# A change to a kernel

A Trainium2 kernel in raw Bass. Each change is traced through the code before it is run; then its result is given, and at the end why.

## The inputs

From the reference program:

~~~python
kernel_name = 'mk_decoder_postln_d1_seqx_r8_bb5d4b'
~~~

The reference program's inputs, by name, type and shape:

~~~text
x: float32 [32, 64, 512]
ctx_4096: float32 [32, 64, 512]
L0_attn_Win: float32 [64, 512]
L0_attn_bin: float32 [64]
L0_attn_ln1_w: float32 [4, 64]
L0_attn_ln1_b: float32 [4, 64]
L0_attn_phz_re: float32 [4, 64]
L0_attn_phz_im: float32 [4, 64]
L0_attn_lc_re: float32 [4, 64]
L0_attn_lc_im: float32 [4, 64]
L0_attn_sc_lin: float32 [4, 64]
L0_attn_ln2_w: float32 [4, 64]
L0_attn_ln2_b: float32 [4, 64]
L0_attn_W1: float32 [4, 256, 64]
L0_attn_b1: float32 [4, 256]
L0_attn_W2: float32 [4, 64, 256]
L0_attn_b2: float32 [4, 64]
L0_attn_lnl_w: float32 [64]
L0_attn_lnl_b: float32 [64]
L0_attn_Wout: float32 [512, 64]
L0_attn_bout: float32 [512]
L0_ffn_weight: float32 [512, 512]
L0_ffn_bias: float32 [512]
~~~

## The kernel

This version passes the check below. Parts that the changes do not touch are left out, as marked.

~~~python
from contextlib import ExitStack
import concourse.bass as bass
import numpy as np
from concourse import mybir
ALU = mybir.AluOpType
ACT = mybir.ActivationFunctionType
AX_X = mybir.AxisListType.X
F32 = mybir.dt.float32
BF16 = mybir.dt.bfloat16
I32 = mybir.dt.int32
P = 128
NB = 32
L = 64
V = 512
D = 64
F = 256
DEPTH = 4
EPS = 1e-5
ROWS = NB * L
PAIRS = ROWS // P
HC = ROWS // 2
SEQ = HC // L
N = 512
VC = V // P
BLK = 32
NBLK = V // BLK
TOP = 8
NG = VC * 2
FIRST = 6
LAG = 4
WROW = PAIRS - VC
TINY = 2.0 ** -100
MAGIC = 1.5 * 2.0 ** 22
SELECTED = -3.0e38
PICKED = -2.9e38
(CY_A, CY_B, CY_N, XQ_B, XW_A, XW_B, XW_N, IC_A, IC_B, OI_A, OI_B, OI_N, IDENT, CENTER, MEAN) = range(15)
NMAT = 15
def correlation_matrices():
    t = np.arange(L, dtype=np.float64)
    def forms(w):
        yr, yi = np.cos(np.outer(w, t)), -np.sin(np.outer(w, t))
        y = np.stack([yr, yr + yi, yi - yr], 1).reshape(-1, L)
        x = np.stack([yr + yi, yr, yi], 1).reshape(-1, L)
        c, s = 2 / L * np.cos(np.outer(w, t)), 2 / L * np.sin(np.outer(w, t))
        corr = np.stack([c - s, s, c], 1).reshape(-1, L)
        back = np.stack([c + s, -s, c], 1).reshape(-1, L)
        return y, x, corr, back
    one, alt, zero = np.ones((1, L)), (-1.0) ** t[None], np.zeros((1, L))
    last = np.eye(L)[L - 1:]
# ... lines 50 to 59 left out
    def into(a, b):
        m = np.zeros((P, P))
        m[:L, :L], m[L:, L:] = a.T, b.T
        return m
    def rest(c, n):
        m = np.zeros((P, P))
        for s in range(2):
            m[s * L:(s + 1) * L, s * 32:(s + 1) * 32] = c.T
            m[s * L:(s + 1) * L, 64 + s * 32:96 + s * 32] = n.T
        return m
# ... lines 70 to 77 left out
(LN1_W, LN1_B, LN2_W, LN2_B, B2, B1_0, B1_1, PHZ_RE, PHZ_IM, LC_RE, LC_IM, SCL) = range(12)
NVEC = 12
BIN, LNL_W, LNL_B = (NVEC * DEPTH + k for k in range(3))
NCOLS = NVEC * DEPTH + 3
T_COS, T_SIN, T_COSG, T_SING, T_R, T_INIT = (k * L for k in range(6))
T_VEC = T_INIT + 2
T_LEN = T_VEC + 7
CTX_RING = 4
SLOTS = 2 * DEPTH
class Chain:
    def __init__(self, eng, sem):
        self.eng, self.sem, self.base, self.n, self.start = eng, sem, 0, 0, 0
    def __call__(self, ins):
        ins.then_inc(self.sem, 1)
        self.n += 1
        return self.base + self.n
    def wait(self, mark):
        self.eng.wait_ge(self.sem, mark)
    def then_wait(self, ins):
        self.wait(self(ins))
    def enter(self, turn, per):
        self.start += self.n
        self.base, self.n, self.per = self.start + per * turn, 0, per
    def leave(self, turns):
        assert self.n == self.per, (self.n, self.per)
        self.start += self.per * turns
        self.base, self.n = self.start, 0
def build(nc, xT, x, ctx_in, consts_in, winT, w1T, w2T, woutT, cols, wq_in, rows, out):
    with ExitStack() as stack:
        def sb(name, shape, dt=F32):
            return stack.enter_context(nc.sbuf_tensor(name, shape, dt))
        def sem(name):
            return stack.enter_context(nc.semaphore(name))
        ps = stack.enter_context(nc.psum_tensor("ps", [P, 8 * N], F32))
        def bank(b):
            return ps[:, b * N:(b + 1) * N]
        ctxf = sb("ctxf", [P, PAIRS * 3 * N])
        X = sb("X", [P, PAIRS * N])
        big = sb("big", [P, 16 * N])
        H = sb("H", [P, HC])
# ... lines 118 to 129 left out
        cur = sb("cur", [P, T_LEN])
        curm = sb("curm", [P, 7])
        bc = sb("bc", [P, 1 + 8 + VC])
        sm = sb("sm", [P, 24 * DEPTH])
        eps = sb("eps", [P, 1])
        hnc = sb("hnc", [P, 2 * P])
        lnv = sb("lnv", [P, 3 * 2 * 8])
        m8 = sb("m8", [P, 2 * NG * TOP])
        g8 = sb("g8", [P, NG * TOP])
        den = sb("den", [P, 2 * NG])
        qs = sb("qs", [P, 2 * 2 * NBLK])
        qa = sb("qa", [P, NBLK])
        xq = sb("xq", [P, V], BF16)
        xqT = ctx_ring[:, 0:N // 2].bitcast(BF16)
        pw = ctxf[:, (3 * PAIRS - 1) * N:3 * PAIRS * N]
        def piece(k, n=1):
            return big[:, k * N:(k + n) * N]
        hid = [piece(q) for q in range(4)]
        hid_last = [piece(4 + q) for q in range(4)]
        V1, V2, U1, U2 = (piece(4 + k) for k in range(4))
        SQ, RS, XN = ([piece(8 + 2 * k + c) for c in range(2)] for k in range(3))
        VB, MB = piece(14), piece(15)
        VB1 = [bank(0), bank(4)]
        HB = [bank(b) for b in (4, 5, 2, 0)]
        HB_LAST = [bank(b) for b in (4, 7, 4, 7)]
        XC = [bank(3), bank(1)]
        PQ = piece(0, 2)
        CR = [piece(2 + k) for k in range(2)]
        CRR, G, WM, WN, WT = (piece(4 + k) for k in range(5))
        PW = [piece(9 + k) for k in range(3)]
        JUNK = piece(12)
        def mat(k):
            return consts[:, k * P:(k + 1) * P]
        s_cols, s_consts, s_mats, s_win_in, s_w2_in, s_wout_in, s_rows, s_x, s_xlate, s_wq_in, s_wl = (
# ... lines 164 to 167 left out
        s_dve, s_actc, s_pool = sem("s_dve"), sem("s_actc"), sem("s_pool")
        s_passed = sem("s_passed")
        (s_zero, s_eps, s_mag, s_tanh, s_winc, s_bc, s_idb, s_winmm, s_h, s_sq1, s_var1, s_rs1, s_xn1, s_silu, s_h2,
         s_xc, s_sq2, s_var2, s_rs2, s_xn2, s_w2c, s_hidmm, s_act, s_mlp, s_cform, s_fe, s_hn) = (
            sem(n) for n in ("s_zero", "s_eps", "s_mag", "s_tanh", "s_winc", "s_bc", "s_idb", "s_winmm", "s_h",
                             "s_sq1", "s_var1", "s_rs1", "s_xn1", "s_silu", "s_h2", "s_xc", "s_sq2", "s_var2",
                             "s_rs2", "s_xn2", "s_w2c", "s_hidmm", "s_act", "s_mlp", "s_cform", "s_fe", "s_hn"))
        s_amax, s_scaled, s_magic, s_rnd, s_qd, s_qt, s_qe = (
            [sem(f"{n}_{k}") for k in "wx"]
            for n in ("s_amax", "s_scaled", "s_magic", "s_rnd", "s_qd", "s_qt", "s_qe"))
# ... lines 178 to 185 left out
        def pair_rows(t, k, g):
            return t[bass.ts(k + g * (PAIRS // 2), P), :]
        def row(n):
            return X[:, bass.ts(n, N)]
        def slot_loop(eng, slot, chain=None, per=0):
            slot(0, 0, 0, "layer", False)
            slot(1, 0, 1, "layer", True)
            with eng.Fori(1, DEPTH) as l:
                if chain:
                    chain.enter(l - 1, per)
                for s in range(2):
                    slot(2 * l + s, l, s, "layer", True)
            if chain:
                chain.leave(DEPTH - 1)
            slot(SLOTS, DEPTH, 0, "last", True)
            slot(SLOTS + 1, DEPTH, 1, "last", False)
        def stage_loop(eng, step, chain=None, per=0):
            for n in range(1, FIRST):
                step(n, n, n % 2, n // 2)
            with eng.Fori(FIRST // 2, PAIRS // 2) as k:
                if chain:
                    chain.enter(k - FIRST // 2, per)
                for g in range(2):
                    step(None, 2 * k + g, g, k)
            if chain:
                chain.leave((PAIRS - FIRST) // 2)
            for n in range(PAIRS, PAIRS + LAG):
                step(n, n, n % 2, n // 2)
        def runs(at, lag):
            return at is None or lag <= at < PAIRS + lag
        def later(at, lag):
            return at is None or lag < at < PAIRS + lag
        assert FIRST > LAG + 1 - 1 and FIRST % 2 == 0 and PAIRS % 2 == 0
        block = stack.enter_context(nc.Block())
        @block.sync
        def _(sp):
            sp.dma_start(raw[:, :], cols).then_inc(s_cols, 16)
            sp.dma_start(win_sb[:, :].rearrange("p (c d) -> p c d", c=VC),
                         winT.rearrange("(c p) d -> p c d", p=P)).then_inc(s_win_in, 16)
            sp.dma_start(consts[:, IDENT * P:], consts_in[:, IDENT * P:]).then_inc(s_mats, 16)
            for cc in range(2):
                for g in range(2):
                    k = 2 * cc + g
                    sp.dma_start(piece(4 * k, 4).rearrange("p (c r) -> p c r", c=VC),
                                 xT.rearrange("(c p) r -> p c r", p=P)[:, :, g * HC + cc * N:g * HC + (cc + 1) * N]
                                 ).then_inc(s_xt[k], 16)
            sp.dma_start(consts[:, 0:IDENT * P], consts_in[:, 0:IDENT * P]).then_inc(s_consts, 16)
            for r in range(2):
                sp.dma_start(ctx_ring[:, r * N:(r + 1) * N], pair_rows(ctx_in, r // 2, r % 2)).then_inc(s_ctx[r], 16)
            sp.dma_start(w2_all[:, :].rearrange("p (l d) -> p l d", d=D),
                         w2T.rearrange("(l p) d -> p l d", p=P)).then_inc(s_w2_in, 16)
            sp.wait_ge(s_zero, 2)
            def layer_weights(l):
                for g in range(2):
                    sp.dma_start(w1z[g * D:(g + 1) * D, g * F:(g + 1) * F],
                                 w1T[bass.ts(l, D), :]).then_inc(s_wl, 16)
            layer_weights(0)
            sp.dma_start(X[:, WROW * N:].rearrange("p (t k) -> p t k", t=VC),
                         wq_in.rearrange("(t p) k -> p t k", p=P)).then_inc(s_wq_in, 16)
            for r in range(2, 4):
                sp.dma_start(ctx_ring[:, r * N:(r + 1) * N], pair_rows(ctx_in, r // 2, r % 2)).then_inc(s_ctx[r], 16)
            for g in range(2):
                sp.dma_start(woz[g * D:(g + 1) * D, g * V:(g + 1) * V], woutT).then_inc(s_wout_in, 16)
            sp.dma_start(rows_sb[:, :], rows.partition_broadcast(P)).then_inc(s_rows, 16)
            def load_x(k0, k1, s):
                for g in range(2):
                    sp.dma_start(X[:, :].rearrange("p (k g c) -> p k g c", g=2, c=V)[:, k0:k1, g, :],
                                 x[g * HC + k0 * P:g * HC + k1 * P, :].rearrange("(k p) c -> p k c", p=P)
                                 ).then_inc(s, 16)
            load_x(0, WROW // 2, s_x)
            with sp.Fori(1, DEPTH) as l:
                for r in range(CTX_RING):
                    sp.wait_ge(s_cform, 3 * (CTX_RING * l + r + 1 - CTX_RING))
                    sp.dma_start(ctx_ring[:, r * N:(r + 1) * N],
                                 pair_rows(ctx_in, 2 * l + r // 2, r % 2)).then_inc(s_ctx[r], 16)
                sp.wait_ge(s_mlp, 2 * l)
                layer_weights(l)
            sp.wait_ge(s_qt[0], VC)
            load_x(WROW // 2, PAIRS // 2, s_xlate)
            with sp.Fori(0, PAIRS // 2) as k:
                for g in range(2):
                    sp.wait_ge(s_ln[2], 2 * k + g + 1)
                    sp.dma_start(pair_rows(out, k, g), row(2 * k + g)).then_inc(s_store, 16)
            sp.wait_ge(s_store, 16 * PAIRS)
        @block.tensor
        def _(pe):
# ... lines 272 to 278 left out
            for cc in range(2):
                for g in range(2):
                    pe.wait_ge(s_xt[2 * cc + g], 16)
                for c in range(VC):
                    for g in range(2):
                        last = mm(ps[g * D:(g + 1) * D, cc * N:(cc + 1) * N], win_sb[:, c * D:(c + 1) * D],
                                  piece(4 * (2 * cc + g) + c), start=(c == 0), stop=(c == VC - 1))
                last.then_inc(s_winmm, 1)
            pe.wait_ge(s_consts, 16)
            pe.wait_ge(s_idb, 1)
            def y_stage(at, n, u):
                if at == 0:
                    pe.wait_ge(s_wout_in, 32)
                    pe.wait_ge(s_rs1, SLOTS + 1)
                pe.wait_ge(s_hnc, n + 1)
                if later(at, 0):
                    pe.wait_ge(s_sum[0], n)
                mm(bank(0), hnc[:, u * P:(u + 1) * P], woz[:, u * V:(u + 1) * V], start=True, stop=True
                   ).then_inc(s_y, 1)
            def q_stage(at, n):
                pe.wait_ge(s_ln[0], n + 1)
                for b, w in enumerate((XW_A, XQ_B)):
                    if runs(at, 2):
                        pe.wait_ge(s_pw, 3 * n - 4 + b)
                    mm(bank(5 + b), mat(w), row(n), start=True, stop=True).then_inc(s_q, 1)
            def corr_stage(at, n):
                pe.wait_ge(s_pq, 2 * n + 2)
                if later(at, 0):
                    pe.wait_ge(s_ce, n)
                for j in range(VC):
                    for b, w in ((0, IC_A), (1, IC_B)):
                        last = mm(ps[:, 2 * N + j * P:2 * N + (j + 1) * P],
                                  PQ[:, b * N + j * P:b * N + (j + 1) * P], mat(w), start=(b == 0), stop=(b == 1))
                last.then_inc(s_c, 1)
            def slot(m, l, s, first, second):
                def context(*tiles):
                    if first == "layer":
                        for t in tiles:
                            r = 2 * s + t // 3
                            if t % 3 == 0:
                                pe.wait_ge(s_ctx[r], 16 * l + 16)
                            if not (isinstance(m, int) and m == 0 and t < 2):
                                pe.wait_ge(s_fe, 6 * m + t - 1)
                            mm(bank(6 + t % 2), mat((CY_A, CY_B, CY_N)[t % 3]), ctx_ring[:, r * N:(r + 1) * N],
                               start=True, stop=True).then_inc(s_cform, 1)
                o = 1 - s
                early = first == "last" and s == 0
                hb, hs = (HB_LAST, hid_last) if early else (HB, hid)
                if second:
                    pe.wait_ge(s_h2, m)
                    if not (isinstance(m, int) and m < 2):
                        pe.wait_ge(s_h, m)
                    mm(XC[o], mat(CENTER), H[:, o * N:(o + 1) * N], start=True, stop=False,
                       skip_group_check=True).then_inc(s_xc, 1)
                if first:
                    pe.wait_ge(s_sq1, m + 1)
                    mm(VB1[first == "last" and s == 1], mat(MEAN), SQ[s],
                       start=True, stop=True).then_inc(s_var1, 1)
                context(0)
                if second:
                    pe.wait_ge(s_sq2, m)
                    mm(bank(2), mat(MEAN), SQ[o], start=True, stop=True).then_inc(s_var2, 1)
                context(1, 2)
                if early:
                    y_stage(0, 0, 0)
                if second and s == 1:
                    pe.wait_ge(s_wl, 32 * l + 32)
                for q in range(4):
                    if second:
                        if q == 0:
                            pe.wait_ge(s_xn2, m)
                        if early and q == 2:
                            q_stage(0, 0)
                        if early and q >= 2:
                            pe.wait_ge(s_act, 4 * m + q - 5)
                        mm(hb[q], w1z[:, q * P:(q + 1) * P], XN[o], start=True, stop=True).then_inc(s_hidmm, 1)
                context(3)
                context(4)
                if first == "layer" and s == 1:
                    transposes(0, l + 1, bank(4))
                if second:
                    pe.wait_ge(s_act, 4 * m)
                    pe.wait_ge(s_w2c, l + 1 if s == 1 else l)
                    for j in range(2):
                        for g in range(2):
                            last = mm(XC[o][g * D:(g + 1) * D, :], w2c[:, j * D:(j + 1) * D], hs[2 * g + j],
                                      start=False, stop=(j == 1), skip_group_check=True)
                    last.then_inc(s_mlp, 1)
                context(5)
                if early:
                    pe.wait_ge(s_rs2, m)
                    corr_stage(0, 0)
            def transposes(which, count, to):
                pe.wait_ge(s_qd[which], count)
                dst = to.bitcast(BF16)
                for c in range(VC):
                    last = nc.tensor.transpose(dst[:, c * P:(c + 1) * P], xq[:, c * P:(c + 1) * P], ident_bf[:, :])
                last.then_inc(s_qt[which], 1)
            slot_loop(pe, slot)
            pe.wait_ge(s_qe[0], VC)
            pe.wait_ge(s_hn, 2)
            def step(at, n, u, k):
                if runs(at, 0):
                    y_stage(at, n, u)
                if runs(at, 4):
                    if runs(at, 2):
                        pe.wait_ge(s_wte, n - 1)
                    transposes(1, n - 3, bank(3))
                if runs(at, 2):
                    if later(at, 2):
                        pe.wait_ge(s_sum[1], n - 2)
                    for b, w in enumerate((OI_A, OI_B, OI_N)):
                        pe.wait_ge(s_pw, 3 * n - 5 + b)
                        last = mm(bank(4), mat(w), PW[b], start=(b == 0), stop=(b == 2))
                    last.then_inc(s_o, 1)
                if runs(at, 4):
                    pe.wait_ge(s_qe[1], n - 3)
                    if later(at, 4):
                        pe.wait_ge(s_sum[2], n - 4)
                    for c in range(VC):
                        last = mm(bank(1), xqT[:, c * P:(c + 1) * P], wqT[:, c * V:(c + 1) * V],
                                  start=(c == 0), stop=(c == VC - 1))
                    last.then_inc(s_f, 1)
                if runs(at, 0):
                    q_stage(at, n)
                if runs(at, 1):
                    pe.wait_ge(s_wn, n)
                    for j in range(VC):
                        last = nc.tensor.transpose(ps[:, 3 * N + j * P:3 * N + (j + 1) * P],
                                                   WN[:, j * P:(j + 1) * P], mat(IDENT))
                    last.then_inc(s_wt, 1)
                if runs(at, 0):
                    corr_stage(at, n)
                if runs(at, 1):
                    pe.wait_ge(s_wte, n)
                    for b, w, to in ((0, XW_A, 7), (1, XW_B, 5), (2, XW_N, 6)):
                        if b == 0 and later(at, 1):
                            pe.wait_ge(s_pw, 3 * n - 5)
                        mm(bank(to), mat(w), WT, start=True, stop=True).then_inc(s_w, 1)
            stage_loop(pe, step)
        @block.scalar
        def _(act):
            a = nc.scalar.activation
            nc.scalar.preload_act_table_set("silu_and_others")
            act.wait_ge(s_mag, 1)
            a(sm[:, 4 * DEPTH:5 * DEPTH], sm[:, 3 * DEPTH:4 * DEPTH], ACT.Sqrt).then_inc(s_tanh, 1)
            act.wait_ge(s_mag, 2)
            a(sm[:, 16 * DEPTH:17 * DEPTH], sm[:, 15 * DEPTH:16 * DEPTH], ACT.Tanh).then_inc(s_tanh, 1)
            act.wait_ge(s_eps, 1)
            act.wait_ge(s_winmm, 2)
            chain = Chain(act, s_actc)
            def statistics(k, par, m):
                st = lnv[:, (2 * k + par) * 8:(2 * k + par + 1) * 8]
                act.wait_ge(s_sum[k], m + 1)
                chain.then_wait(nc.scalar.mul(st[:, 1:2], st[:, 0:1], -1.0 / V))
                act.sem_inc(s_passed, 1)
                chain.then_wait(a(JUNK, row(m), ACT.Square, bias=st[:, 1:2], accum_out=st[:, 2:3]))
                chain.then_wait(a(st[:, 3:4], st[:, 2:3], ACT.Ln, bias=eps[:, :], scale=1.0 / V))
                return a(st[:, 4:5], st[:, 3:4], ACT.Exp, scale=-0.5)
            def slot(m, l, s, first, second):
                o = 1 - s
                early = first == "last" and s == 0
                hb, hs = (HB_LAST, hid_last) if early else (HB, hid)
                def context(*tiles):
                    if first == "layer":
                        for t in tiles:
                            act.wait_ge(s_cform, 6 * m + t + 1)
                            act.sem_inc(s_passed, 1)
                            a(ctxf[:, bass.ts(6 * m + t, N)], bank(6 + t % 2), ACT.Copy).then_inc(s_fe, 1)
                if first:
                    act.wait_ge(s_h, m + 1)
                    a(SQ[s], H[:, s * N:(s + 1) * N], ACT.Square).then_inc(s_sq1, 1)
                if second:
                    act.wait_ge(s_xc, m)
                    a(SQ[o], XC[o], ACT.Square).then_inc(s_sq2, 1)
                    if first == "layer" or s == 0:
                        act.wait_ge(s_cform, 6 * m)
                        act.sem_inc(s_passed, 1)
                        a(ctxf[:, bass.ts(6 * m - 1, N)], bank(7), ACT.Copy).then_inc(s_fe, 1)
                if first:
                    act.wait_ge(s_var1, m + 1)
                    chain.then_wait(a(RS[s], VB1[first == "last" and s == 1], ACT.Ln, bias=eps[:, :]))
                    a(RS[s], RS[s], ACT.Exp, scale=-0.5).then_inc(s_rs1, 1)
                context(0)
                if second:
                    act.wait_ge(s_var2, m)
                    chain.then_wait(a(RS[o], bank(2), ACT.Ln, bias=eps[:, :]))
                    a(RS[o], RS[o], ACT.Exp, scale=-0.5).then_inc(s_rs2, 1)
                if early:
                    statistics(0, 0, 0).then_inc(s_rstd[0], 1)
                if first == "layer" or second:
                    nc.scalar.preload_act_table_set("silu_and_others")
                if first == "layer":
                    act.wait_ge(s_xn1, m + 1)
                    a(SQ[s], XN[s], ACT.Silu, bias=cur[:, T_VEC + LN1_B:T_VEC + LN1_B + 1],
                      scale=cur[:, T_VEC + LN1_W:T_VEC + LN1_W + 1]).then_inc(s_silu, 1)
                for q in range(4):
                    if second:
                        act.wait_ge(s_hidmm, 4 * m + q - 3)
                        a(hs[q], hb[q], ACT.Silu, bias=curm[:, B1_0 + q % 2:B1_0 + q % 2 + 1]
                          ).then_inc(s_act, 1)
                    if q == 1 or q == 2:
                        context(q)
                if first == "layer" or second:
                    nc.scalar.preload_act_table_set("natural_log_exp_and_others")
                context(3)
                if first == "layer" and s == 1:
                    act.wait_ge(s_qt[0], l + 1)
                    act.sem_inc(s_passed, 1)
                    a(wqT[:, :].rearrange("p (c n) -> p c n", c=VC)[:, :, bass.ts(l, P)],
                      bank(4).bitcast(BF16)[:, 0:V].rearrange("p (c n) -> p c n", c=VC), ACT.Copy
                      ).then_inc(s_qe[0], 1)
                context(4)
                if first == "last" and s == 1:
                    corr_out(0, 0)
            def corr_out(n, u):
                act.wait_ge(s_c, n + 1)
                a(CR[u], bank(2), ACT.Copy).then_inc(s_ce, 1)
            nc.scalar.preload_act_table_set("natural_log_exp_and_others")
            slot_loop(act, slot, chain, 4)
            def step(at, n, u, k):
                v = 1 - u
                if runs(at, 1):
                    act.wait_ge(s_d, 2 * n)
                    a(g8[:, :], g8[:, :], ACT.Exp).then_inc(s_g, 1)
                    a(G, G, ACT.Exp).then_inc(s_g, 1)
                if runs(at, 0):
                    statistics(0, u, n).then_inc(s_rstd[0], 1)
                if runs(at, 4):
                    act.wait_ge(s_qt[1], n - 3)
                    a(xqT, bank(3).bitcast(BF16)[:, 0:V], ACT.Copy).then_inc(s_qe[1], 1)
                if runs(at, 2):
                    statistics(1, u, n - 2).then_inc(s_rstd[1], 1)
                if runs(at, 1):
                    act.wait_ge(s_wt, n)
                    a(WT, bank(3), ACT.Copy).then_inc(s_wte, 1)
                if runs(at, 4):
                    st = lnv[:, (4 + u) * 8:(5 + u) * 8]
                    chain.then_wait(statistics(2, u, n - 4))
                    chain.then_wait(a(st[:, 5:6], st[:, 1:2], ACT.Copy, scale=st[:, 4:5]))
                    act.sem_inc(s_passed, 1)
                    a(row(n - 4), row(n - 4), ACT.Identity, bias=st[:, 5:6], scale=st[:, 4:5]).then_inc(s_ln[2], 1)
                if runs(at, 0):
                    corr_out(n, u)
            stage_loop(act, step, chain, 22)
        @block.gpsimd
        def _(pool):
            g_ = nc.gpsimd
            chain = Chain(pool, s_pool)
            g_.memset(woz[:, :], 0.0).then_inc(s_zero, 1)
            def blocks(ap):
                return ap.rearrange("p (b k) -> p b k", k=BLK)
            def scaled(which, src, par, count):
                pool.wait_ge(s_amax[which], count)
                g_.tensor_tensor(blocks(VB), blocks(src), qs[:, (2 * par + 1) * NBLK:(2 * par + 2) * NBLK]
                                 .unsqueeze(2).broadcast_to([P, NBLK, BLK]), ALU.mult).then_inc(s_scaled[which], 1)
            def rounded(which, count):
                pool.wait_ge(s_magic[which], count)
                chain.then_wait(g_.tensor_tensor(VB, VB, MB, ALU.add))
                g_.tensor_tensor(VB, VB, MB, ALU.subtract).then_inc(s_rnd[which], 1)
            def add_bout(n0, n1, s):
                xs = X[:, n0 * N:n1 * N].rearrange("p (n c) -> p n c", c=V)
                g_.tensor_tensor(xs, xs, rows_sb[:, 0:V].unsqueeze(1).broadcast_to([P, n1 - n0, V]), ALU.add
                                 ).then_inc(s, 1)
            def slot(m, l, s, first, second):
                if first == "layer":
                    if s == 0:
                        if not (isinstance(m, int) and m == 0):
                            pool.wait_ge(s_qd[0], l)
                        scaled(0, X[:, bass.ds(WROW * N + l * N, N)], 0, l + 1)
                    else:
                        rounded(0, l + 1)
            pool.wait_ge(s_wq_in, 16)
            pool.wait_ge(s_winmm, 2)
            slot_loop(pool, slot, chain, 1)
            pool.wait_ge(s_x, 32)
            pool.wait_ge(s_rows, 16)
            for n in range(0, WROW, 4):
                add_bout(n, n + 4, s_xb)
            pool.wait_ge(s_hn, 1)
            for n in range(2):
                g_.tensor_copy(hnc[:, n * P:(n + 1) * P], H[:, 0:P]).then_inc(s_hnc, 1)
            def step(at, n, u, k):
                v = 1 - u
                if at == 2:
                    pool.wait_ge(s_hn, 2)
                if runs(at, 0) and at != 1:
                    if later(at, 1):
                        pool.wait_ge(s_y, n - 1)
                    pool.sem_inc(s_passed, 1)
                    g_.tensor_copy(hnc[:, u * P:(u + 1) * P], H[:, bass.ts(k, P)]).then_inc(s_hnc, 1)
                if runs(at, 1):
                    pool.wait_ge(s_m8, n)
                    top = m8[:, v * NG * TOP:(v + 1) * NG * TOP].rearrange("p (g k) -> p g k", k=TOP)
                    g_.tensor_tensor(g8[:, :].rearrange("p (g k) -> p g k", k=TOP), top,
                                     top[:, :, 0:1].broadcast_to([P, NG, TOP]), ALU.subtract).then_inc(s_d, 1)
                    g_.tensor_tensor(G.rearrange("p (g k) -> p g k", k=L), CR[v].rearrange("p (g k) -> p g k", k=L),
                                     top[:, :, 0:1].broadcast_to([P, NG, L]), ALU.subtract).then_inc(s_d, 1)
                if runs(at, 3):
                    if later(at, 3):
                        pool.wait_ge(s_qd[1], n - 3)
                    scaled(1, row(n - 3), v, n - 2)
                if runs(at, 1):
                    if later(at, 1):
                        pool.wait_ge(s_wt, n - 1)
                    pool.wait_ge(s_wm, n)
                    pool.wait_ge(s_rden, n)
                    g_.tensor_tensor(WN.rearrange("p (g k) -> p g k", k=L), WM.rearrange("p (g k) -> p g k", k=L),
                                     den[:, NG:2 * NG].unsqueeze(2).broadcast_to([P, NG, L]), ALU.mult
                                     ).then_inc(s_wn, 1)
                if runs(at, 3):
                    rounded(1, n - 2)
                    g_.tensor_tensor(row(n - 3), row(n - 3), rows_sb[:, V:2 * V], ALU.add).then_inc(s_x2b, 1)
                if at == 2:
                    pool.wait_ge(s_xlate, 32)
                    add_bout(WROW, PAIRS, s_xblate)
            stage_loop(pool, step, chain, 2)
        @block.vector
        def _(dve):
            v_ = nc.vector
            tt, ts, stt = v_.tensor_tensor, v_.tensor_scalar, v_.scalar_tensor_tensor
            v_.memset(w1z[:, :], 0.0).then_inc(s_zero, 1)
            v_.memset(eps[:, :], EPS).then_inc(s_eps, 1)
            ch = Chain(dve, s_dve)
            do = ch.then_wait
            def vec(k):
                return raw[:, k * DEPTH:(k + 1) * DEPTH]
            def s_(k):
                return sm[:, k * DEPTH:(k + 1) * DEPTH]
            TB = tab[:, :].rearrange("p (l t) -> p l t", l=DEPTH)
            def tb(at, n=1):
                return TB[:, :, at:at + n]
            def col(ap):
                return ap.unsqueeze(2)
# ... lines 613 to 616 left out
            do(ts(s_(2), s_(0), 0.0, None, ALU.is_equal))
            tt(s_(3), s_(0), s_(2), ALU.add).then_inc(s_mag, 1)
            dve.wait_ge(s_win_in, 16)
            wv = win_sb[:, :].rearrange("p (c d) -> p c d", c=VC)
            do(v_.tensor_reduce(bc[:, 9:9 + VC], wv, AX_X, ALU.add))
            do(ts(bc[:, 9:9 + VC], bc[:, 9:9 + VC], 1.0 / D, None, ALU.mult))
            tt(wv, wv, bc[:, 9:9 + VC].unsqueeze(2).broadcast_to([P, VC, D]), ALU.subtract).then_inc(s_winc, 1)
            dve.wait_ge(s_tanh, 1)
            do(v_.reciprocal(s_(5), s_(4)))
# ... lines 626 to 673 left out
            for cc in range(2):
                dve.wait_ge(s_winmm, cc + 1)
                ts(H[:, cc * N:(cc + 1) * N], bank(cc), bc[:, 0:1], None, ALU.add).then_inc(s_h, 1)
            dve.wait_ge(s_w2_in, 16)
            w2v = w2_all[:, :].rearrange("p (l d) -> p l d", d=D)
# ... lines 679 to 681 left out
            dve.wait_ge(s_mats, 16)
            v_.tensor_copy(ident_bf[:, :], mat(IDENT)).then_inc(s_idb, 1)
            dve.wait_ge(s_wq_in, 16)
            def blocks(ap):
                return ap.rearrange("p (b k) -> p b k", k=BLK)
            def exponents(dst, src):
                return ts(dst.bitcast(I32), src.bitcast(I32), 0x7F800000, None, ALU.bitwise_and)
            def scales(which, src, par):
                sc = qs[:, 2 * par * NBLK:(2 * par + 1) * NBLK]
                do(v_.tensor_reduce(qa[:, :], blocks(src), AX_X, ALU.max,
                                       apply_absolute_value=True))
                do(exponents(qa[:, :], qa[:, :]))
                do(ts(sc, qa[:, :], TINY, 0.25, ALU.max, ALU.mult))
                v_.reciprocal(qs[:, (2 * par + 1) * NBLK:(2 * par + 2) * NBLK], sc).then_inc(s_amax[which], 1)
            def magic(which, count):
                dve.wait_ge(s_scaled[which], count)
                do(ts(VB, VB, 6.0, -6.0, ALU.min, ALU.max))
                do(exponents(MB, VB))
                ts(MB, MB, 1.0, MAGIC, ALU.max, ALU.mult).then_inc(s_magic[which], 1)
            def quantised(which, par, count):
                dve.wait_ge(s_rnd[which], count)
                tt(blocks(xq[:, :]), blocks(VB), qs[:, 2 * par * NBLK:(2 * par + 1) * NBLK].unsqueeze(2)
                   .broadcast_to([P, NBLK, BLK]), ALU.mult).then_inc(s_qd[which], 1)
            def seqs(ap):
                return ap.rearrange("p (s t) -> p s t", t=L)
            def table(at):
                return cur[:, at:at + L].unsqueeze(1).broadcast_to([P, SEQ // 2, L])
            def normalise(k, par, m):
                st = lnv[:, (2 * k + par) * 8:(2 * k + par + 1) * 8]
                dve.wait_ge(s_rstd[k], m + 1)
                ts(row(m), row(m), st[:, 1:2], st[:, 4:5], ALU.add, ALU.mult).then_inc(s_ln[k], 1)
            def residual(k, par, m, b):
                st = lnv[:, (2 * k + par) * 8:(2 * k + par + 1) * 8]
                stt(row(m), bank(b), 0.0, row(m), ALU.add, ALU.add, accum_out=st[:, 0:1]).then_inc(s_sum[k], 1)
            def pair_forms(n, b):
                dve.wait_ge(s_q, 2 * n + b + 1)
                tt(PQ[:, b * N:(b + 1) * N], bank(5 + b), ctxf[:, bass.ds(n * 3 * N + b * N, N)], ALU.mult
                   ).then_inc(s_pq, 1)
            def largest(n, u):
                dve.wait_ge(s_ce, n + 1)
                dve.sem_inc(s_passed, 1)
                top = m8[:, u * NG * TOP:(u + 1) * NG * TOP]
                for g in range(NG):
                    last = v_.max(top[:, g * TOP:(g + 1) * TOP], CR[u][:, g * L:(g + 1) * L])
                last.then_inc(s_m8, 1)
            def slot(m, l, s, first, second):
                o = 1 - s
                h, ho = H[:, s * N:(s + 1) * N], H[:, o * N:(o + 1) * N]
                early = first == "last" and s == 0
                if first == "layer" and s == 0:
                    if not (isinstance(m, int) and m == 0):
                        dve.wait_ge(s_h2, m)
                    ch(v_.tensor_copy(cur[:, :], tab[:, bass.ts(l, T_LEN)]))
                    scales(0, X[:, bass.ds(WROW * N + l * N, N)], 0)
                if first == "layer" and s == 1:
                    if not (isinstance(m, int) and m == 1):
                        dve.wait_ge(s_h, m + 1)
                    ch(v_.tensor_copy(curm[:, :], tab[:, bass.ds(l * T_LEN + T_VEC, 7)]))
                    do(v_.tensor_copy(w2c[:, :], w2_all[:, bass.ts(l, 2 * D)]))
                    dve.sem_inc(s_w2c, 1)
                    magic(0, l + 1)
                if first == "layer":
                    dve.wait_ge(s_rs1, m + 1)
                    tt(XN[s], h, RS[s], ALU.mult).then_inc(s_xn1, 1)
                if first == "last":
                    dve.wait_ge(s_rs1, m + 1)
                    do(tt(h, h, RS[s], ALU.mult))
                    ts(h, h, raw[:, LNL_W:LNL_W + 1], raw[:, LNL_B:LNL_B + 1], ALU.mult, ALU.add).then_inc(s_hn, 1)
                if second:
                    dve.wait_ge(s_rs2, m)
                    do(tt(XN[o], XC[o], RS[o], ALU.mult))
                    ts(XN[o], XN[o], curm[:, LN2_W:LN2_W + 1], curm[:, LN2_B:LN2_B + 1], ALU.mult, ALU.add
                       ).then_inc(s_xn2, 1)
                if early:
                    dve.wait_ge(s_xb, 1)
                    dve.wait_ge(s_y, 1)
                    residual(0, 0, 0, 0)
                    normalise(0, 0, 0)
                    pair_forms(0, 0)
                    pair_forms(0, 1)
                if first == "layer":
                    rf = RS[s]
                    dve.wait_ge(s_xn1, m + 1)
                    ch(v_.tensor_copy(seqs(rf), table(T_R)))
                    if s == 1:
                        quantised(0, 0, l + 1)
                    dve.wait_ge(s_silu, m + 1)
                    v1 = ch(tt(seqs(V1), seqs(SQ[s]), table(T_COS), ALU.mult))
                    v2 = ch(tt(seqs(V2), seqs(SQ[s]), table(T_SIN), ALU.mult))
                    ch.wait(v1)
                    v1 = ch(ts(seqs(V1)[:, :, 0:1], seqs(V1)[:, :, 0:1], cur[:, T_INIT:T_INIT + 1], None, ALU.add))
                    ch.wait(v2)
                    v2 = ch(ts(seqs(V2)[:, :, 0:1], seqs(V2)[:, :, 0:1], cur[:, T_INIT + 1:T_INIT + 2], None,
                               ALU.add))
                    ch.wait(v1)
                    u1 = ch(v_.tensor_tensor_scan(U1, rf, V1, 0.0, ALU.mult, ALU.add))
                    ch.wait(v2)
                    u2 = ch(v_.tensor_tensor_scan(U2, rf, V2, 0.0, ALU.mult, ALU.add))
                    ch.wait(u1)
                    u1 = ch(tt(seqs(U1), seqs(U1), table(T_COSG), ALU.mult))
                    ch.wait(u2)
                    u2 = ch(tt(seqs(U2), seqs(U2), table(T_SING), ALU.mult))
                    ch.wait(u1)
                    do(tt(h, h, U1, ALU.add))
                    tt(h, h, U2, ALU.add).then_inc(s_h2, 1)
                if second:
                    dve.wait_ge(s_mlp, m)
                    ts(ho, XC[o], curm[:, B2:B2 + 1], None, ALU.add).then_inc(s_h, 1)
            slot_loop(dve, slot, ch, 30)
            largest(0, 0)
            def step(at, n, u, k):
                v = 1 - u
                def weight_forms(m, b, to):
                    dve.wait_ge(s_w, 3 * m + b + 1)
                    tt(PW[b], bank(to), ctxf[:, bass.ds(m * 3 * N + b * N, N)], ALU.mult).then_inc(s_pw, 1)
                if at is not None and at % 4 == 0 and at < WROW:
                    dve.wait_ge(s_xb, at // 4 + 1)
                if at == FIRST - 1:
                    dve.wait_ge(s_xb, WROW // 4)
                    dve.wait_ge(s_xblate, 1)
                if runs(at, 2):
                    weight_forms(n - 2, 1, 5)
                    weight_forms(n - 2, 2, 6)
                if runs(at, 0):
                    dve.wait_ge(s_y, n + 1)
                    residual(0, u, n, 0)
                if runs(at, 1):
                    top = m8[:, v * NG * TOP:(v + 1) * NG * TOP]
                    dve.wait_ge(s_m8, n)
                    dve.sem_inc(s_passed, 1)
                    for g in range(NG):
                        last = v_.match_replace(CRR[:, g * L:(g + 1) * L], top[:, g * TOP:(g + 1) * TOP],
                                                CR[v][:, g * L:(g + 1) * L], SELECTED)
                    last.then_inc(s_mr, 1)
                    dve.wait_ge(s_g, 2 * n)
                    do(v_.tensor_reduce(den[:, 0:NG], g8[:, :].rearrange("p (g k) -> p g k", k=TOP), AX_X, ALU.add))
                    v_.reciprocal(den[:, NG:2 * NG], den[:, 0:NG]).then_inc(s_rden, 1)
                    dve.wait_ge(s_mr, n)
                    if later(at, 1):
                        dve.wait_ge(s_wn, n - 1)
                    stt(WM, CRR, PICKED, G, ALU.is_lt, ALU.mult).then_inc(s_wm, 1)
                if runs(at, 0):
                    normalise(0, u, n)
                if runs(at, 2):
                    dve.wait_ge(s_o, n - 1)
                    residual(1, u, n - 2, 4)
                if runs(at, 3):
                    magic(1, n - 2)
                if runs(at, 0):
                    pair_forms(n, 0)
                if runs(at, 4):
                    dve.wait_ge(s_f, n - 3)
                    dve.wait_ge(s_x2b, n - 3)
                    residual(2, u, n - 4, 1)
                if runs(at, 0):
                    pair_forms(n, 1)
                if runs(at, 2):
                    normalise(1, u, n - 2)
                    dve.wait_ge(s_ln[1], n - 1)
                    dve.sem_inc(s_passed, 1)
                    scales(1, row(n - 2), u)
                if runs(at, 3):
                    quantised(1, v, n - 2)
                if runs(at, 0):
                    largest(n, u)
                if runs(at, 1):
                    weight_forms(n - 1, 0, 7)
            stage_loop(dve, step, ch, 12)
def kernel(**inputs):
    import numpy as _np
    import concourse.bacc as _bacc
    from concourse import mybir as _mybir
    from concourse.bass_utils import run_bass_kernel_spmd as _run
    v = {k: _np.asarray(a) for k, a in inputs.items()}
    flat = v["x"].reshape(ROWS, V)
    def by_channel(name):
        a = v["L0_attn_" + name]
        return _np.tile(a.reshape(-1, D).T, (2, 1))
    b1 = v["L0_attn_b1"].reshape(DEPTH, 2, P)
    cols = _np.concatenate(
        [by_channel(n) for n in ("ln1_w", "ln1_b", "ln2_w", "ln2_b", "b2")] + [b1[:, 0].T, b1[:, 1].T]
        + [by_channel(n) for n in ("phz_re", "phz_im", "lc_re", "lc_im", "sc_lin", "bin", "lnl_w", "lnl_b")], 1)
    arrays = {
        "xT": flat.T,
        "x": flat,
        "ctx": v["ctx_4096"].reshape(ROWS, V),
        "consts": correlation_matrices(),
        "winT": v["L0_attn_Win"].T,
        "w1T": v["L0_attn_W1"].transpose(0, 2, 1).reshape(DEPTH * D, F),
        "w2T": v["L0_attn_W2"].transpose(0, 2, 1).reshape(DEPTH * F, D),
        "woutT": v["L0_attn_Wout"].T,
        "cols": cols,
        "wq": v["L0_ffn_weight"],
        "rows": _np.concatenate([v["L0_attn_bout"], v["L0_ffn_bias"]]),
    }
    arrays = {f"in_{k}_dram": _np.ascontiguousarray(a) for k, a in arrays.items()}
    nc = _bacc.Bacc("TRN2", target_bir_lowering=False, num_devices=1)
    args = [nc.dram_tensor(k, a.shape, _mybir.dt.from_np(a.dtype), kind="ExternalInput").ap()
            for k, a in arrays.items()]
    out = nc.dram_tensor("out_0_dram", (ROWS, V), F32, kind="ExternalOutput").ap()
    build(nc, *args, out)
    r = _run(nc, [arrays], core_ids=[0])
    return r.results[0]["out_0_dram"].reshape(NB, L, V)
~~~

## The check

Each version is built for the chip and then run in the instruction-level simulator with its race detector on. The run must end, and the outputs must be finite and agree with the reference within bounds. A version can fail by a data race, a semaphore race, a deadlock, NaN or inf, wrong values, a read of memory that it has not written, or a refusal by the build. The simulator fills memory that was never written with NaN and refuses most reads of bytes that still belong to an earlier tile. The race detector takes semaphore waits and drains, with what follows from them, as order. Queue order serves between TensorE's matmuls and transposes, except in the row-tile case below; on another engine it does not order a compute instruction's write after an earlier compute instruction's read, whatever the distance. It also counts as data races, when nothing orders them, two engines on one PSUM bank and 32-partition quadrant, reads included; two matmuls from different row tiles of one tiling mode into one bank and quadrant; and two Pool instructions in which different Q7 cores both read or both write the same 16 partitions, the cores being counted from each operand's start partition. A wait on an engine's compute instruction covers its earlier compute instructions. Most reads of SBUF or PSUM bytes last written under another tensor's name are refused, padding included.

## Change 1, to the kernel above

~~~diff
--- before.py
+++ after.py
@@ -145,11 +145,11 @@
         def piece(k, n=1):
             return big[:, k * N:(k + n) * N]
         hid = [piece(q) for q in range(4)]
-        hid_last = [piece(4 + q) for q in range(4)]
+        hid_last = [piece(k) for k in (8, 10, 14, 15)]
         V1, V2, U1, U2 = (piece(4 + k) for k in range(4))
+        SQ_LAST, RS_LAST = piece(13), piece(14)
         SQ, RS, XN = ([piece(8 + 2 * k + c) for c in range(2)] for k in range(3))
         VB, MB = piece(14), piece(15)
-        VB1 = [bank(0), bank(4)]
         HB = [bank(b) for b in (4, 5, 2, 0)]
         HB_LAST = [bank(b) for b in (4, 7, 4, 7)]
         XC = [bank(3), bank(1)]
@@ -198,9 +198,10 @@
             if chain:
                 chain.leave(DEPTH - 1)
             slot(SLOTS, DEPTH, 0, "last", True)
+        def last_slot(slot):
             slot(SLOTS + 1, DEPTH, 1, "last", False)
         def stage_loop(eng, step, chain=None, per=0):
-            for n in range(1, FIRST):
+            for n in range(2, FIRST):
                 step(n, n, n % 2, n // 2)
             with eng.Fori(FIRST // 2, PAIRS // 2) as k:
                 if chain:
@@ -324,6 +325,7 @@
                 o = 1 - s
                 early = first == "last" and s == 0
                 hb, hs = (HB_LAST, hid_last) if early else (HB, hid)
+                var1, sq, rs = (bank(4), SQ_LAST, RS_LAST) if first == "last" and s == 1 else (bank(0), SQ[s], RS[s])
                 if second:
                     pe.wait_ge(s_h2, m)
                     if not (isinstance(m, int) and m < 2):
@@ -332,7 +334,7 @@
                        skip_group_check=True).then_inc(s_xc, 1)
                 if first:
                     pe.wait_ge(s_sq1, m + 1)
-                    mm(VB1[first == "last" and s == 1], mat(MEAN), SQ[s],
+                    mm(var1, mat(MEAN), sq,
                        start=True, stop=True).then_inc(s_var1, 1)
                 context(0)
                 if second:
@@ -354,6 +356,9 @@
                         mm(hb[q], w1z[:, q * P:(q + 1) * P], XN[o], start=True, stop=True).then_inc(s_hidmm, 1)
                 context(3)
                 context(4)
+                if early:
+                    corr_stage(0, 0)
+                    y_stage(1, 1, 1)
                 if first == "layer" and s == 1:
                     transposes(0, l + 1, bank(4))
                 if second:
@@ -365,20 +370,14 @@
                                       start=False, stop=(j == 1), skip_group_check=True)
                     last.then_inc(s_mlp, 1)
                 context(5)
-                if early:
-                    pe.wait_ge(s_rs2, m)
-                    corr_stage(0, 0)
             def transposes(which, count, to):
                 pe.wait_ge(s_qd[which], count)
                 dst = to.bitcast(BF16)
                 for c in range(VC):
                     last = nc.tensor.transpose(dst[:, c * P:(c + 1) * P], xq[:, c * P:(c + 1) * P], ident_bf[:, :])
                 last.then_inc(s_qt[which], 1)
-            slot_loop(pe, slot)
-            pe.wait_ge(s_qe[0], VC)
-            pe.wait_ge(s_hn, 2)
             def step(at, n, u, k):
-                if runs(at, 0):
+                if runs(at, 0) and at != 1:
                     y_stage(at, n, u)
                 if runs(at, 4):
                     if runs(at, 2):
@@ -392,6 +391,8 @@
                         last = mm(bank(4), mat(w), PW[b], start=(b == 0), stop=(b == 2))
                     last.then_inc(s_o, 1)
                 if runs(at, 4):
+                    if at == LAG:
+                        pe.wait_ge(s_qe[0], VC)
                     pe.wait_ge(s_qe[1], n - 3)
                     if later(at, 4):
                         pe.wait_ge(s_sum[2], n - 4)
@@ -415,6 +416,9 @@
                         if b == 0 and later(at, 1):
                             pe.wait_ge(s_pw, 3 * n - 5)
                         mm(bank(to), mat(w), WT, start=True, stop=True).then_inc(s_w, 1)
+            slot_loop(pe, slot)
+            step(1, 1, 1, 0)
+            last_slot(slot)
             stage_loop(pe, step)
         @block.scalar
         def _(act):
@@ -435,10 +439,14 @@
                 chain.then_wait(a(JUNK, row(m), ACT.Square, bias=st[:, 1:2], accum_out=st[:, 2:3]))
                 chain.then_wait(a(st[:, 3:4], st[:, 2:3], ACT.Ln, bias=eps[:, :], scale=1.0 / V))
                 return a(st[:, 4:5], st[:, 3:4], ACT.Exp, scale=-0.5)
+            def corr_out(n, u):
+                act.wait_ge(s_c, n + 1)
+                a(CR[u], bank(2), ACT.Copy).then_inc(s_ce, 1)
             def slot(m, l, s, first, second):
                 o = 1 - s
                 early = first == "last" and s == 0
                 hb, hs = (HB_LAST, hid_last) if early else (HB, hid)
+                var1, sq, rs = (bank(4), SQ_LAST, RS_LAST) if first == "last" and s == 1 else (bank(0), SQ[s], RS[s])
                 def context(*tiles):
                     if first == "layer":
                         for t in tiles:
@@ -447,7 +455,7 @@
                             a(ctxf[:, bass.ts(6 * m + t, N)], bank(6 + t % 2), ACT.Copy).then_inc(s_fe, 1)
                 if first:
                     act.wait_ge(s_h, m + 1)
-                    a(SQ[s], H[:, s * N:(s + 1) * N], ACT.Square).then_inc(s_sq1, 1)
+                    a(sq, H[:, s * N:(s + 1) * N], ACT.Square).then_inc(s_sq1, 1)
                 if second:
                     act.wait_ge(s_xc, m)
                     a(SQ[o], XC[o], ACT.Square).then_inc(s_sq2, 1)
@@ -457,8 +465,8 @@
                         a(ctxf[:, bass.ts(6 * m - 1, N)], bank(7), ACT.Copy).then_inc(s_fe, 1)
                 if first:
                     act.wait_ge(s_var1, m + 1)
-                    chain.then_wait(a(RS[s], VB1[first == "last" and s == 1], ACT.Ln, bias=eps[:, :]))
-                    a(RS[s], RS[s], ACT.Exp, scale=-0.5).then_inc(s_rs1, 1)
+                    chain.then_wait(a(rs, var1, ACT.Ln, bias=eps[:, :]))
+                    a(rs, rs, ACT.Exp, scale=-0.5).then_inc(s_rs1, 1)
                 context(0)
                 if second:
                     act.wait_ge(s_var2, m)
@@ -479,6 +487,8 @@
                           ).then_inc(s_act, 1)
                     if q == 1 or q == 2:
                         context(q)
+                if early:
+                    corr_out(0, 0)
                 if first == "layer" or second:
                     nc.scalar.preload_act_table_set("natural_log_exp_and_others")
                 context(3)
@@ -489,11 +499,6 @@
                       bank(4).bitcast(BF16)[:, 0:V].rearrange("p (c n) -> p c n", c=VC), ACT.Copy
                       ).then_inc(s_qe[0], 1)
                 context(4)
-                if first == "last" and s == 1:
-                    corr_out(0, 0)
-            def corr_out(n, u):
-                act.wait_ge(s_c, n + 1)
-                a(CR[u], bank(2), ACT.Copy).then_inc(s_ce, 1)
             nc.scalar.preload_act_table_set("natural_log_exp_and_others")
             slot_loop(act, slot, chain, 4)
             def step(at, n, u, k):
@@ -520,6 +525,8 @@
                     a(row(n - 4), row(n - 4), ACT.Identity, bias=st[:, 5:6], scale=st[:, 4:5]).then_inc(s_ln[2], 1)
                 if runs(at, 0):
                     corr_out(n, u)
+            step(1, 1, 1, 0)
+            last_slot(slot)
             stage_loop(act, step, chain, 22)
         @block.gpsimd
         def _(pool):
@@ -560,7 +567,7 @@
                 g_.tensor_copy(hnc[:, n * P:(n + 1) * P], H[:, 0:P]).then_inc(s_hnc, 1)
             def step(at, n, u, k):
                 v = 1 - u
-                if at == 2:
+                if at == 3:
                     pool.wait_ge(s_hn, 2)
                 if runs(at, 0) and at != 1:
                     if later(at, 1):
@@ -592,6 +599,7 @@
                 if at == 2:
                     pool.wait_ge(s_xlate, 32)
                     add_bout(WROW, PAIRS, s_xblate)
+            step(1, 1, 1, 0)
             stage_loop(pool, step, chain, 2)
         @block.vector
         def _(dve):
@@ -728,6 +736,10 @@
                 o = 1 - s
                 h, ho = H[:, s * N:(s + 1) * N], H[:, o * N:(o + 1) * N]
                 early = first == "last" and s == 0
+                rs = RS_LAST if first == "last" and s == 1 else RS[s]
+                if first == "last" and s == 1:
+                    dve.wait_ge(s_mlp, SLOTS)
+                    ts(h, XC[s], curm[:, B2:B2 + 1], None, ALU.add).then_inc(s_h, 1)
                 if first == "layer" and s == 0:
                     if not (isinstance(m, int) and m == 0):
                         dve.wait_ge(s_h2, m)
@@ -745,7 +757,7 @@
                     tt(XN[s], h, RS[s], ALU.mult).then_inc(s_xn1, 1)
                 if first == "last":
                     dve.wait_ge(s_rs1, m + 1)
-                    do(tt(h, h, RS[s], ALU.mult))
+                    do(tt(h, h, rs, ALU.mult))
                     ts(h, h, raw[:, LNL_W:LNL_W + 1], raw[:, LNL_B:LNL_B + 1], ALU.mult, ALU.add).then_inc(s_hn, 1)
                 if second:
                     dve.wait_ge(s_rs2, m)
@@ -759,6 +771,7 @@
                     normalise(0, 0, 0)
                     pair_forms(0, 0)
                     pair_forms(0, 1)
+                    largest(0, 0)
                 if first == "layer":
                     rf = RS[s]
                     dve.wait_ge(s_xn1, m + 1)
@@ -784,11 +797,10 @@
                     ch.wait(u1)
                     do(tt(h, h, U1, ALU.add))
                     tt(h, h, U2, ALU.add).then_inc(s_h2, 1)
-                if second:
+                if second and not early:
                     dve.wait_ge(s_mlp, m)
                     ts(ho, XC[o], curm[:, B2:B2 + 1], None, ALU.add).then_inc(s_h, 1)
             slot_loop(dve, slot, ch, 30)
-            largest(0, 0)
             def step(at, n, u, k):
                 v = 1 - u
                 def weight_forms(m, b, to):
@@ -846,6 +858,8 @@
                     largest(n, u)
                 if runs(at, 1):
                     weight_forms(n - 1, 0, 7)
+            step(1, 1, 1, 0)
+            last_slot(slot)
             stage_loop(dve, step, ch, 12)
 def kernel(**inputs):
     import numpy as _np
~~~

### Trace

1. Hunks in order.
- Names: `hid_last` becomes pieces 8, 10, 14, 15; new `SQ_LAST`=piece 13, `RS_LAST`=piece 14; `VB1` goes.
- `slot_loop` stops after slot 8 (m=8, early); `last_slot` issues slot 9. `stage_loop` starts at n=2; step 1 is called apart.
- PE slot: var1/sq/rs choice; `corr_stage(0, 0)` and `y_stage(1, 1, 1)` move before the early MLP matmul; the waits `s_rs2`, `s_qe[0]`, `s_hn` 2 go or move; step 1 skips y.
- PE order: slots 0-8, step 1, slot 9, stages 2 on.
- ACT: `corr_out(0,0)` sits in slot 8 after the silus; step 1 precedes slot 9.
- Pool: the `s_hn` 2 wait moves to at==3; step 1 is called apart.
- DVE: the `ho` update of slot 8 moves to the start of slot 9; `largest(0,0)` moves into slot 8; step 1 precedes slot 9.

2. Piece map: SQ = 8, 9; RS = 10, 11; XN = 12, 13; VB, MB = 14, 15; PQ = 0, 1; CR = 2, 3; CRR, G, WM, WN, WT = 4 to 8; PW = 9, 10, 11; JUNK = 12. In slot 8, s=0, o=1: SQ[0]=8, RS[0]=10, SQ[1]=9, RS[1]=11, XN[1]=13.

3. Does `hid_last` overwrite live data? Piece 8 was SQ[0], read by the var1 matmul of m=8; ACT writes it after `act.wait_ge(s_hidmm, 4*m+q-3)`, on a later PE instruction, which covers var1. Piece 10 is RS[0], read by DVE `tt(h, h, RS[s])` before `s_xn2` 8; hidmm waits for `s_xn2` 8. Pieces 14, 15 are VB, MB of the quantiser: last use is DVE `quantised(0,0,4)` in slot 7, before h2 of slot 7, before s_xn2. Ordered.

4. Slot 8 on PE, counts. Hidden q=0 to bank 4, q=1 to bank 7, then q=2 waits `s_act` 4*8+2-5=29, q=3 waits 30. s_act before slot 8 is 28 (slots 1-7), so 29 is q=0. `q_stage(0,0)` waits `s_ln[0]` 1 and writes banks 5, 6. Bank 7 for q=1: last reader was ACT's copy of context 5 in slot 7, `6*m-1`, done in slot 8 before var1; it precedes on ACT `s_rs2` 8, which leads to xn2. Ordered.

5. Early corr. PE: `s_pq` 2, then bank 2 matmuls. Bank 2 last reader: ACT `Ln` from bank 2 (var2), before `s_rs2` 8. DVE waits `s_rs2` before `s_xn2` and before pq. Closed without the removed wait. Next `y_stage(1,1,1)`: `s_hnc` 2, `later(1,0)` so `s_sum[0]` 1; writes bank 0. Bank 0 last reader is the DVE residual of pair 0, covered by s_sum. Pool supplies hnc slot 1 from H[:, 0:P], after `s_hn` 1: `for n in range(2)`, both copies of H columns 0:128 (k=0). Fine.

6. MLP of slot 8: PE waits `s_act` 32, `s_w2c` 4. ACT order: silus (q=3 needs hidmm 32, then s_act 32), then `corr_out`. PE issues q=3 before corr; no cycle. XC[1]=bank 1 accumulates with `start=False`. In between, does anything write bank 1? The XC center matmul opened bank 1 earlier in slot 8; y goes to bank 0, corr to bank 2. Different banks. Closed.

7. PE step 1 now before slot 9. `runs(1,4)`, `runs(1,2)` false. `q_stage(1,1)`: `s_ln[0]` 2, banks 5, 6; `runs(1,2)` false so no s_pw wait. Readers of banks 5, 6 were pair_forms(0), which DVE did before normalise(1). `runs(1,1)`: `s_wn` 1, transposes into bank 3. Bank 3 = XC[0]. XC[0] last use: slot 7 (o=0) s_mlp 7, read by DVE `ho` in slot 7. Slot 9 reads `XC[s]` with s=1: bank 1. So bank 1 must survive step 1: step 1 writes banks 5, 6, 3, 2, 7, 5, 6. Not bank 1. Good; bank 4 is free after q=2's silu.

8. corr_stage(1,1): `s_pq` 4, `s_ce` 1. Then w matmuls: `s_wte` 1, banks 7, 5, 6; `later(1,1)` false. Bank 7's readers: silu q=3, s_act 32 already awaited by PE. Banks 5, 6: q read by pair_forms(1), and corr_stage(1) waits s_pq 4. Closed.

9. Step 1 buffers against slot 8 leftovers, and slot 9. WT = piece 8: ACT writes `WT`, after `s_wt` 1; piece 8 holds hid_last[0], read by the MLP matmul, earlier on PE than the transpose; ordered. G = 5, WM, CRR, WN at 4-7: V1, V2, U1, U2 of slot 7, last accessed by DVE (`tt(h,h,U2)`, s_h2 8). Pool's G write waits `s_m8` 1, DVE later than h2; ordered. JUNK = piece 12 (XN[0]) is written by ACT in statistics(0,0,0) in slot 8: XN[0] was last read by PE's hidmm of slot 7 and ACT covers it via s_hidmm. PQ = 0, 1 and CR = 2, 3 are `hid` of slot 7: PE mlp 7 read them; DVE waited `s_mlp` 7 in slot 7. CR[0] is written by ACT after s_c. CR[1] likewise. Fine.

10. DVE order: slot 8 contains `largest(0,0)`, waiting `s_ce` 1. ACT corr_out(0,0) needs `s_c` 1 from PE corr, needing `s_pq` 2, issued earlier on DVE. Does ACT's path to corr_out wait on DVE later than largest? silus need hidmm only, hidmm needs `s_xn2` 8 and `s_ln[0]` 1: earlier. No cycle.

11. DVE step 1 trip: at=1: `s_y` 2 (PE y_stage before MLP: good), residual(0,1,1,0), then match_replace with `s_m8` 1, `s_g` 2 (Pool s_d after m8, ACT exps), `s_rden`, wm; normalise(0,1,1) waits `s_rstd[0]` 2: ACT step 1 does g exps, then statistics(0,1,1). pair_forms(1,0), (1,1) need s_q 3, 4; PE q_stage(1) waits `s_ln[0]` 2. largest(1,1) waits `s_ce` 2: ACT order is WT copy (`s_wt` 1) then corr_out(1). PE: q, `s_wn` 1 transposes, corr. WN from Pool waits s_wm, s_rden 1. weight_forms(0,0,7) waits `s_w` 1. No cycle: PE reaches step 1 after MLP, whose waits are ACT only.

12. Residual 1 needs row 1 with bout: `s_xb` 1 covers rows 0-3, awaited in slot 8. Pool order: xb adds, hn wait 1, hnc, step 1. Pool step(1) runs before at=2, when it waits `s_y` 1 ; at==3 waits `s_hn` 2. Pool at=2 copies `H[:, ts(1, P)]` to hnc[0]: k=1, u=0 gives H columns 128:256. At 3: k=1, u=1 as well. Does hnc hold both groups? woz has `w1z`-like halves: u picks the partition half by zero rows, hnc columns by k. Then H partitions hold g; half s=0 columns 0:512 are k=0..3, pairs n=0..7. Slot 8 normalises s=0, columns 0:512, with `s_hn` 1. So the second half is needed at n=8; `s_hn` 2 at n=3 suffices.

13. Slot 9 in the middle. DVE: `s_mlp` 8, `ts(h, XC[1], ...)` with B2 from curm, s_h. s_h sums: initial 2, slots 1-7 seven, now the tenth. Slot 9 ACT waits `s_h` m+1=10. Matches. H half s=1 last read: Pool hnc reads columns 0:256 only; PE center read of H[:,512:] was before mlp. Closed. ACT Square writes SQ_LAST = piece 13 = XN[1], read by PE hidmm of slot 8, ordered via s_mlp to s_h. PE var1 into bank 4: waits `s_sq1` 10; bank 4's last reader silu q=2. RS_LAST = piece 14 = hid_last[2], read by PE MLP; ordered by s_var1.

14. Who uses piece 14 otherwise? VB, Pool `scaled(1, ...)` at n=3 writes piece 14. Pool waits `s_hn` 2 at==3, placed before that, and DVE reads RS_LAST before s_hn 2. Closed. Piece 13 has no later user. MB is written by DVE later, after PE MLP (hid_last[3]) via s_mlp 8. PW[1], PW[2] = 10, 11 and PW[0] = 9: weight_forms(0,0) writes piece 9 in step 1; piece 9 = SQ[1], read by var2 in slot 8, long before s_w. weight_forms(0,1) at n=2 writes piece 10, hid_last[1], after s_mlp. Fine.

15. Bank 4 between var1 of slot 9 and o at n=2: PE writes bank 4 with waits on `s_pw` 1..3; s_pw 2 comes from DVE step 2, after slot 9 in which DVE awaited `s_rs1` 10, an ACT instruction after the Ln. Ordered. Slot 9's PE `first` part waits s_sq1 10; PE y_stage(2) waits `s_hnc` 3, `s_sum[0]` 2: fine. Slot 9 has `second` False and `first` "last", so no other PE work.

16. Chain counts. ACT: chains run outside the loop with base n; `enter` uses start accumulated. Slot 9's single then_wait comes after step 1's chain marks, same program order, so marks stay cumulative. Pool chain per 2: step 1 uses none. DVE the same. ACT step is a closure defined after slot and before use; PE `step` is moved above the call. `corr_out` now precedes slot. `SLOTS` indices: slot_loop's `s_rs1` wait in y_stage, SLOTS+1=9, met by slot 8. Good.

17. The activation table: step 1's Exp and Ln need the set with both. Slot 8 preloads "natural_log_exp_and_others" after `corr_out`; slot 9's condition `first == "layer" or second` is false, so no silu reload. Closed. wqT: ACT s_qe[0] 4 came from slot 7; PE waits at LAG before f. xqT at at=4 overwrites ctx_ring, whose contexts are long read. load_x late on X rows needs s_qt[0] 4 only; the PE transposes for it were in slot 7, and `pw` is not used here. X rows WROW on: WQ scales/scaled reads precede. Unchanged.

18. Partitions: pieces are full [P,512] F32, `hs[2*g+j]` still valid. Pool at 2 waits `s_y` 1 for hnc[0] reuse; PE y_stage(0) done. At 3 `s_y` 2. Fine.

19. Nothing found fails. The riskiest new access is RS_LAST sharing piece 14 with hid_last[2] and VB; `pool.wait_ge(s_hn, 2)` at==3 and the `s_mlp` 8 wait close it. The forecast is a pass, with residual doubt over left-out lines.

Verdict before the run: it passes the check (chance of passing: 80 in 100).

### Result

The version failed with a data race.

~~~text
PsumBankConflict: PSUM bank conflict (core 0): Activation READ(ps) and the earlier PE WRITE(ps) both use PSUM bank 4, partitions 0-31, and nothing orders them: the earlier instruction is PE instruction #203 and engine Activation is only synchronized with PE instructions through #201.
Prior Instruction I-461 :  PE Matmult wait:S[s_pw]>=1 out=[dt.float32@ps_set+2048:[[4096, 128], [1, 512]]] in=[dt.float32@big_set+4608:[[8192, 128], [1, 512]], dt.float32@consts_set+1152:[[1920, 128], [1, 128]]] start_tensor_calc=True stop_tensor_calc=False tile_size=(128, 128) tile_position=(0, 0) 
Current Instruction I-1212 : ACT Activation wait:S[s_var1]>=10 out=[dt.float32@big_set+7168:[[8192, 128], [1, 512]]] in=[dt.float32@ps_set+2048:[[4096, 128], [1, 512]], dt.float32@eps_set:[[1, 128], [1, 1]], 1, 0] func=ActivationFunctionType.Ln  update:S[s_actc]++1
~~~

## Trying a fix

Activation I-1212 is the `Ln` over `var1` = `bank(4)` in slot 9 (`s_var1` 10). PE #203, I-461, reads piece 9 (`PW[0]`, byte 4608 of bf16-free `big` in elements) and writes bank 4: the `b == 0` matmul of stage 2's `s_o` group. It waits for `3 * n - 5 + b` = 1 on `s_pw`. That increment is `weight_forms(0, 0, 7)`, which DVE now issues in `step(1, 1, 1, 0)`, before `last_slot(slot)`. Step 15 relied on `s_pw` 2, but that guards only the next matmul. The `y_stage` waits, `s_hnc` 3 and `s_sum[0]` 2, also precede slot 9's read. Moving step 1 ahead of slot 9 set it off. PE needs a wait for slot 9's `Ln` before bank 4 is opened; `s_rs1` 10, on the following `Exp`, supplies it directly and keeps the new order.

~~~diff
--- before.py
+++ after.py
@@ -385,4 +385,6 @@
                     transposes(1, n - 3, bank(3))
                 if runs(at, 2):
+                    if at == 2:
+                        pe.wait_ge(s_rs1, SLOTS + 2)
                     if later(at, 2):
                         pe.wait_ge(s_sum[1], n - 2)
~~~

`s_rs1` reaches `SLOTS + 2` = 10 at slot 9's `Exp`, which ACT issues after awaiting its `Ln`, so bank 4 is free before the first output matmul. No cycle: that `Exp` needs only DVE's slot 9 update and PE's variance matmul, both before PE stage 2. No increment changes. Other banks and pieces shared with step 1 recount clean; a fault hidden by the first one, or in a left-out line, is the remaining doubt. Chance of passing: 86 in 100.

The patched version passed the check.

The run confirms that the added wait clears the report and that no second fault shows; the patched version was not run on a chip. The patch cures the race, giving up only overlap of the output matmuls with slot 9's `Exp`. "byte 4608": the offset counts elements, 9 * 512. "also precede slot 9's read": `s_hnc` 3 is unordered with it. "needs only": ACT and DVE also finish step 1 first.

## Why change 1 failed

The checker's rule on one PSUM bank and quadrant decides: an engine's read and another engine's write need an order between them.

The first version also put slot 9's variance in bank 4. There `pe.wait_ge(s_hn, 2)` before the stages protected it, since DVE raises that count only after `s_rs1` 10. The try blames the move of step 1 alone, but the change also deletes that wait; keeping that wait on PE, after slot 9 and before the stages, would have kept the bank safe. So would the old order on every engine, with step 1 after slot 9. DVE's old order alone would deadlock, since slot 9 on DVE waits for `s_rs1` 10, which needs PE's slot 9, and PE's step 1, now before it, waits for `s_pq` 4 from DVE's step 1.

The Trainium skill's PSUM page says such a pair, when the two overlap in time on a chip, raises `PSUM_COLLISION` and spoils reads. An earlier write could also replace the variance. A chip could be harmed; not run.

The trace in hindsight. Step 15 went wrong. It named the right pair and wrote "waits on `s_pw` 1..3; s_pw 2 comes from DVE step 2, after slot 9", then closed the whole group as ordered, although the b=0 matmul overwrites the bank on the first count alone.

Step 11 had itself placed `weight_forms(0,0,7)` in DVE's step 1, which step 1 of the trace lists before slot 9. Putting those two facts together shows the race.

Step 1 also listed `s_hn` 2 among waits that "go or move", but no step asked what PE's `pe.wait_ge(s_hn, 2)` had ordered. Step 12 examined only Pool's wait of that name. Step 19's pass falls with step 15. The trace named no second fault, and the patched version's run showed none. Two smaller slips did no harm: step 11 calls the MLP's waits "ACT only", though `s_w2c` is raised by DVE, in slot 7 at the latest, and step 16's "DVE the same", read as no chain marks in step 1, overlooks the `do` on the `den` reduction there.

To carry over. When work is hoisted ahead of a slot and a wait between that slot and the following loop is deleted, check the first write of each multi-matmul group against its own semaphore value and find which instruction now makes that increment; a later wait in the group does not protect the bank from the first matmul.
